# A change to a kernel

A Trainium2 kernel in raw Bass. Each change is traced through the code before it is run; then its result is given, and at the end why.

## The inputs

The reference program's inputs, by name, type and shape:

~~~text
x: float32 [4, 128, 512]
ctx_768: float32 [4, 2048, 384]
mask_BxS_bf1: bool [4, 128]
mask_BxS2_bf1: bool [4, 2048]
L0_xattn_Wq: float32 [512, 128]
L0_xattn_Wk: float32 [384, 128]
L0_xattn_Wv: float32 [384, 512]
L0_xattn_W_film_in: float32 [512, 1024]
L0_xattn_b_film_in: float32 [1024]
L0_xattn_W_film_out: float32 [512, 1024]
L0_xattn_b_film_out: float32 [1024]
L0_xattn_g_norm_in: float32 [512]
L0_xattn_b_norm_in: float32 [512]
L0_xattn_g_norm_out: float32 [512]
L0_xattn_b_norm_out: float32 [512]
L0_xattn_g_ffn: float32 [512]
L0_xattn_b_ffn: float32 [512]
L0_xattn_W1: float32 [512, 2048]
L0_xattn_b1: float32 [2048]
L0_xattn_W2: float32 [2048, 512]
L0_xattn_b2: float32 [512]
L0_xattn_log_dt: float32 [512]
L0_xattn_A_re: float32 [512, 64]
L0_xattn_A_im: float32 [512, 64]
L0_xattn_C_re: float32 [512, 64]
L0_xattn_C_im: float32 [512, 64]
L0_xattn_D_skip: float32 [512]
L0_xattn_mod_gate: float32 []
L0_attn_Wq: float32 [512, 512]
L0_attn_Wk: float32 [512, 512]
L0_attn_Wv: float32 [512, 512]
L0_attn_Wo: float32 [512, 512]
L0_ffn_gate_w: float32 [16, 512]
L0_ffn_w1: float32 [16, 512, 1024]
L0_ffn_w2: float32 [16, 1024, 512]
~~~

## The kernel

This version passes the check below. Parts that the changes do not touch are left out, as marked.

~~~python
import math
from contextlib import ExitStack
import numpy as np
import concourse.bass as bass
from concourse import mybir
P = 128
B, T, D = 4, 128, 512
G, DV = 2048, 384
XH, DH = 4, 32
TOPK = 32
NCH = 32
NST = 64
# ... lines 13 to 15 left out
KD = D // P
KV = DV // P
GC, GT = G // 512, G // P
NT = B * XH
LA, LB = 8, 16
# ... lines 21 to 35 left out
NPH, NSC = NT // 2, 5
# ... lines 37 to 48 left out
def shape_constants():
# ... lines 50 to 74 left out
    put("diag", (q[:, None] // LA % 4 == np.arange(4)[None, :]).astype(float))
# ... lines 76 to 87 left out
def build(nc, I, out, xrows, yrows, kdram):
# ... lines 89 to 91 left out
    with ctx:
# ... lines 93 to 98 left out
        S_ = Sems()
        X = sb("X", [P, B, D])
        XT = sb("XT", [P, B, D])
# ... lines 102 to 104 left out
        KA = sb("KA", [P, D])
        KP = sb("KP", [P, D])
        KB = sb("KB", [P, D])
        WQ = sb("WQ", [P, KD, P])
        WK = sb("WK", [P, KV, P])
        CCT = sb("CCT", [P, KV, B * T])
# ... lines 111 to 129 left out
        MG = sb("MG", [P, 1])
        DSK = sb("DSK", [P, KD])
        B1 = sb("B1", [P, HID // P])
        GFF = sb("GFF", [P, KD])
        BFF = sb("BFF", [P, KD])
        MV2 = sb("MV2", [P, B, 2])
        VE2 = sb("VE2", [P, B])
        RS2 = sb("RS2", [P, B])
        NB2 = sb("NB2", [P, B])
# ... lines 139 to 164 left out
        def at(off, *shape):
# ... lines 166 to 170 left out
            elif len(shape) == 3:
# ... lines 172 to 174 left out
        CXT = [at(6144, KV, 512), at(7680, KV, 512), at(0, KV, 512), at(1536, KV, 512)]
# ... lines 176 to 182 left out
        SA = [at(31744 + 512 * n, D) for n in range(4)] + [CCT[:, n, :] for n in range(3)] \
# ... lines 184 to 186 left out
        PM = at(31744, P, LA)
        PW = at(32768, P, LA)
        AL, UT, A1, A2 = (at(33792 + 512 * n, D) for n in range(4))
        ZA = at(35840, P, LA)
        MA = at(36864, P, LA)
        KRAW = QT[:, :].rearrange("p (a b) -> p a b", b=P)
        KTD, DTE, RDEN = KA, KA, KP
# ... lines 194 to 197 left out
        WV = at(11264, KV, D)
        WFI = [at(6144 + 2 * D * k, 2 * D) for k in range(KD)]
        WFO = [at(o, 2 * D) for o in (19456, 20480, 13312, 14336)]
        G_IN, B_IN = at(10240, D), at(10752, D)
        BFI, BFO = at(29696, 2, D), at(30720, 2, D)
        CTT, XL = at(15360, KD, B * T), at(17408, B, D)
# ... lines 204 to 220 left out
        H, HTL = CCT[:, 0:2, :].rearrange("p a b -> p (a b)"), CCT[:, 2, :]
# ... lines 222 to 224 left out
        Y = [XT[:, 0, :], XT[:, 1, :]]
        OWM, OWT = XT[:, 2, :], [XT[:, 3, :], KA[:, :]]
# ... lines 227 to 233 left out
        PS = ctx.enter_context(nc.psum_tensor("PS", [P, 8, 512], fp32))
        block = ctx.enter_context(nc.Block())
        class Chain:
            def __init__(self, eng, name):
                self.eng, self.sem, self.n = eng, S_[name], 0
            def __call__(self, ins):
                self.n += 1
                ins.then_inc(self.sem, 1)
                self.eng.wait_ge(self.sem, self.n)
        @block.sync
        def _(eng):
            def load(dst, src, sem):
                eng.dma_start(dst, src).then_inc(S_[sem], 16)
# ... lines 247 to 261 left out
            load(MU8[:, :].rearrange("p g -> p g"),
                 I["mask_ctx"].unsqueeze(0).broadcast_to([P // B, B, G]), "ld_mask")
# ... lines 264 to 273 left out
            load(MG[:, :], I["mod_gate"].partition_broadcast(P), "ld_small")
# ... lines 275 to 280 left out
            eng.dma_start(xrows[0:NSLOT, :].rearrange("(c p) d -> p c d", p=P),
                          ZRO.unsqueeze(1).broadcast_to([P, NXC, D])).then_inc(S_["st_zero"], 16)
# ... lines 283 to 296 left out
            eng.wait_ge(S_["s_ps"], GC * (NPH - 2))
            for k in range(KD):
                load(WFI[k], I["W_film_in"][k * P:(k + 1) * P, :], "ld_wfi")
            load(G_IN, I["g_in"].partition_broadcast(P), "ld_vin")
            load(B_IN, I["b_in"].partition_broadcast(P), "ld_vin")
            eng.wait_ge(S_["s_ps"], GC * NPH)
            load(WV[:, :, :], I["Wv"].rearrange("(k p) n -> p k n", p=P), "ld_wv")
# ... lines 304 to 308 left out
            eng.wait_ge(S_["masked"], NT - 2)
            for k in range(2):
                load(WFO[k], I["W_film_out"][k * P:(k + 1) * P, :], "ld_wfo")
            eng.wait_ge(S_["masked"], NT)
            for k in range(2, KD):
                load(WFO[k], I["W_film_out"][k * P:(k + 1) * P, :], "ld_wfo")
# ... lines 315 to 323 left out
            eng.wait_ge(S_["ct_ps"], KD + 1)
# ... lines 325 to 362 left out
        def _(eng):
# ... lines 364 to 367 left out
            def add_head(i):
# ... lines 369 to 371 left out
                eng.wait_ge(S_["masked"], i + 1)
# ... lines 373 to 391 left out
            def magnitudes(q):
                eng.wait_ge(S_["trig"], 2 * q + 1)
                eng.tensor_tensor(PM, ZA, MA, ALU.mult).then_inc(S_["pm"], 1)
                eng.wait_ge(S_["pm"], q + 1)
                for lo, hi in ((0, NST), (NST, 0)):
                    eng.dma_start(PW[hi:hi + NST], PM[lo:lo + NST]).then_inc(S_["swap"], 16)
# ... lines 398 to 401 left out
            def powers(q):
                eng.wait_ge(S_["swap"], 32 * (q + 1))
                a1, a2 = (v[:, q * P:(q + 1) * P].unsqueeze(2).broadcast_to([P, P, LA]) for v in (A1, A2))
                link(eng.tensor_tensor(PM, PM, a1, ALU.mult))
                link(eng.tensor_tensor(PW, PW, a2, ALU.mult))
                eng.tensor_tensor(PM, PM, PW, ALU.subtract).then_inc(S_["powers"], 1)
            def gains(b):
                eng.wait_ge(S_["xn"], b + 1)
                link(eng.tensor_tensor(XL[:, b, :], XL[:, b, :], G_IN, ALU.mult))
                eng.tensor_tensor(XL[:, b, :], XL[:, b, :], B_IN, ALU.add).then_inc(S_["xlg"], 1)
            def ratios():
                are, aim, cr, ci = (ABC[:, n, :] for n in range(4))
                tt, ts = eng.tensor_tensor, eng.tensor_scalar
                mul, add, sub = ALU.mult, ALU.add, ALU.subtract
# ... lines 416 to 423 left out
                link(tt(SA[1], SA[1], cr, sub))
                link(tt(SA[1], SA[1], RDEN[:, :], mul))
            def coefficients():
                tt, ts = eng.tensor_tensor, eng.tensor_scalar
                mul, add, sub = ALU.mult, ALU.add, ALU.subtract
# ... lines 429 to 439 left out
                link(tt(SA[2], SA[2], SA[4], sub))
                link(ts(A1, SA[2], c("sign"), 1.0, mul, mul))
                link(tt(SA[2], SA[0], SA[3], mul))
                link(tt(SA[4], SA[1], SA[6], mul))
                tt(A2, SA[2], SA[4], add).then_inc(S_["coef"], 1)
# ... lines 445 to 451 left out
            eng.wait_ge(S_["var"], 3)
            eng.tensor_tensor(RS2[:, :], VE2[:, :], c("mhalf"), ALU.pow).then_inc(S_["rstd"], 1)
            eng.wait_ge(S_["ld_mask"], 16)
            eng.tensor_scalar(MROW[:, :], MU8[:, :], -MASKED, MASKED, ALU.mult, ALU.add).then_inc(S_["mask_row"], 1)
            ratios()
            fractions(0)
            coefficients()
            for i in range(2, NT + 2):
                q, k = divmod(i, 4)
                if k == 0 and 1 <= q < 4:
                    powers(q - 1)
                add_head(i - 2)
                if k == 2 and 1 <= q < 4:
# ... lines 465 to 471 stand in the diff
                gains(b)
            eng.wait_ge(S_["gate"], 4)
            for b in range(B):
                eng.tensor_tensor(XT[:, b, :], XT[:, b, :], BFO[:, 1, :], ALU.add).then_inc(S_["xtb"], 1)
            eng.wait_ge(S_["ld_far"], 16)
            eng.tensor_scalar(IDB[:, :], ident, 1.0, None, ALU.mult).then_inc(S_["maskb"], 1)
            eng.tensor_scalar(CMB[:, :], c("causal"), 1.0, None, ALU.mult).then_inc(S_["maskb"], 1)
            eng.tensor_scalar(TRIB[:, :], c("tri"), 1.0, None, ALU.mult).then_inc(S_["maskb"], 1)
            for b in range(B):
                rstd(4 + b, b, b + 1)
            for b in range(B):
                rstd(8 + 2 * b, b, b + 1)
                rstd(9 + 2 * b, b, b + 1)
# ... lines 485 to 488 left out
            for b in range(B):
                for k in range(2):
                    eng.indirect_dma_start(xrows, bass.IndirectOffsetOnAxis(ap=SCU[:, b, k:k + 1], axis=0),
                                           XL[:, b, :], None).then_inc(S_["st_x"], 16)
# ... lines 493 to 501 left out
        def _(eng):
            link = Chain(eng, "act_chain")
            def columns(b, bank, ps, done):
                eng.wait_ge(S_[ps], b + 1)
                eng.activation(TT[:, :, b * T:(b + 1) * T], PS[:, bank, :].rearrange("p (a b) -> p a b", b=T),
                               ACT.Copy).then_inc(S_[done], 1)
            def context_keys(b, chunks):
                for k in chunks:
                    n = GC * b + k
                    eng.wait_ge(S_["kt_ps"], n + 1)
                    if k == 0 and b >= 2:
                        eng.wait_ge(S_["s_ps"], 2 * GC * (b - 1))
                    eng.activation(KT[b % 2][:, k * 512:(k + 1) * 512], PS[:, 4 + n % 2, :], ACT.Copy)\
                       .then_inc(S_["kt_sb"], 1)
            def scores(m, chunks):
                for k in chunks:
                    n = GC * m + k
                    eng.wait_ge(S_["s_ps"], n + 1)
                    for j in range(2):
                        i = 2 * m + j
                        if k == 0 and i >= NSC:
                            eng.wait_ge(S_["masked"], i - NSC + 1)
                        eng.activation(SC[i % NSC][:, k * 512:(k + 1) * 512], PS[:, 2 * (k % 2) + j, :], ACT.Copy)\
                           .then_inc(S_["s_sb"], 1)
            def exponentials(m):
                eng.wait_ge(S_["topk"], m + 1)
                pair = [(i, V32[:, i % 4, :], SM[:, i % 4, :]) for i in (2 * m, 2 * m + 1)]
                for i, v, a in pair:
                    link(eng.activation(a[:, 0:1], v[:, 0:1], ACT.Copy, scale=-SCALE))
                for i, v, a in pair:
                    link(eng.activation(EV[:, :], v, ACT.Exp, bias=a[:, 0:1], scale=SCALE, accum_out=a[:, 1:2]))
                for i, v, a in pair:
                    link(eng.activation(a[:, 2:3], a[:, 1:2], ACT.Ln, scale=float(XH)))
                for i, v, a in pair:
                    link(eng.activation(a[:, 3:4], a[:, 2:3], ACT.Identity, bias=a[:, 0:1], scale=-1.0))
                for i, v, a in pair:
                    if i >= 2:
                        eng.wait_ge(S_["added"], sums_until(i - 2))
                    eng.activation(W[i % 2], SC[i % NSC], ACT.Exp, bias=a[:, 3:4], scale=SCALE)\
                       .then_inc(S_["e_done"], 1)
            def attended_rows(b, part):
                for k in part:
                    eng.wait_ge(S_["at_ps"], 4 * b + k + 1)
                    if b and k == 0:
                        eng.wait_ge(S_["cc_ps"], b)
                    eng.activation(AT[:, 4 * k:4 * k + 4, :], PS[:, 5 + k % 2, :]
                                   .rearrange("p (a b) -> p a b", b=P), ACT.Copy).then_inc(S_["at_sb"], 1)
            def attended(b):
                eng.wait_ge(S_["cc_ps"], b + 1)
                eng.activation(CC[:, :], PS[:, 6, 0:DV], ACT.Copy, scale=TM[:, b:b + 1]).then_inc(S_["cc_sb"], 1)
                eng.wait_ge(S_["cct_ps"], b + 1)
                eng.activation(CCT[:, :, b * T:(b + 1) * T], PS[:, 6, 0:DV].rearrange("p (a b) -> p a b", b=P),
                               ACT.Copy).then_inc(S_["cct_sb"], 1)
# ... lines 555 to 577 stand in the diff
            def text_columns(b, bank):
                eng.wait_ge(S_["tr_ps"], b + 1)
                eng.activation(TT[:, :, b * T:(b + 1) * T], PS[:, bank, :].rearrange("p (a b) -> p a b", b=T),
                               ACT.Copy).then_inc(S_["tr_sb"], 1)
            eng.wait_ge(S_["ld_x"], 16)
            eng.dma_start(DTE[:, :], I["log_dt"].partition_broadcast(P)).then_inc(S_["ld_dt"], 16)
            for n, a in ((1, "A_im"), (0, "A_re")):
                for half in (0, NST):
                    eng.dma_start(ABC[half:half + NST, n, :], I[a]).then_inc(S_["ld_a"], 16)
            eng.wait_ge(S_["ld_dt"], 16)
            eng.activation(DTE[:, :], DTE[:, :], ACT.Exp).then_inc(S_["dt"], 1)
            context_keys(0, range(1))
            text_columns(0, 0)
            context_keys(0, range(1, 2))
            eng.wait_ge(S_["q_ps"], 1)
            eng.activation(QT[:, 0:T], PS[:, 6, 0:T], ACT.Copy).then_inc(S_["q_sb"], 1)
            eng.wait_ge(S_["ut"], 1)
            lag_turns(0)
            context_keys(0, range(2, 3))
            scores(0, range(2))
            eng.wait_ge(S_["phase"], 1)
            eng.activation(SA[4], AL, ACT.Tanh, scale=0.5).then_inc(S_["s4"], 1)
            eng.activation(SA[5], AL, ACT.Exp).then_inc(S_["s4"], 1)
            context_keys(0, range(3, 4))
            scores(0, range(2, 4))
            step_turns(0)
            eng.activation(SA[2], SA[2], ACT.Sin, scale=TWO_PI).then_inc(S_["s4"], 1)
            eng.activation(SA[3], SA[3], ACT.Sin, scale=TWO_PI).then_inc(S_["s4"], 1)
            eng.preload_act_table_set("natural_log_exp_and_others")
            for m in range(NPH + 1):
                q, late = divmod(m, 2)
                if 2 <= m:
                    exponentials(m - 1)
                if late:
                    if m + 1 < NPH:
                        scores(m + 1, (0, 1))
                    if q:
                        attended_rows(q - 1, (0, 1))
                    if m + 1 < NPH:
# ... lines 617 to 672 stand in the diff
                    last = eng.activation(TT[:, k, b * T:(b + 1) * T], PS[:, 5, k * P:(k + 1) * P], ACT.Identity,
                                          bias=BFF[:, k:k + 1], scale=GFF[:, k:k + 1])
                last.then_inc(S_["th_sb"], 1)
            for b in range(B):
                ffn_columns(b)
            eng.wait_ge(S_["x3"], B)
            for f in range(HID // P):
                eng.wait_ge(S_["f1_ps"], f + 1)
                eng.activation(GEL[:, f, :], PS[:, f % 8, :], ACT.Gelu, bias=B1[:, f:f + 1])\
                   .then_inc(S_["gelu"], 1)
            for b in range(3):
                columns(b, 4 + b % 2, "ta_ps", "ta_sb")
            def projected(n):
                a, u = PROJ[n]
                dst = {"q": QA, "k": KS, "v": VA}[a]
                eng.wait_ge(S_["qkv_ps"], n + 1)
                eng.activation(dst[:, u, :], PS[:, PROJ_BANK[n], :], ACT.Copy).then_inc(S_["qkv_sb"], 1)
            def exponents(u):
                for j in range(4):
                    eng.wait_ge(S_["a_shift"], 4 * u + j + 1)
                    eng.activation(PB[:, j, :], PB[:, j, :], ACT.Exp, scale=SCALE).then_inc(S_["a_exp"], 1)
            def row_reciprocals(u):
# ... lines 695 to 698 left out
                eng.activation(ARC, ARC, ACT.Exp, scale=-1.0).then_inc(S_["a_rec"], 1)
            def weights(u, part):
                for j in part:
# ... lines 702 to 704 left out
                    eng.activation(PBT[:, j, :], PS[:, 4 + j % 2, :], ACT.Copy).then_inc(S_["pt_sb"], 1)
# ... lines 706 to 733 left out
            for j in range(2):
                eng.wait_ge(S_["first_ps"], j + 1)
                eng.activation(XET[:, 2 * j:2 * j + 2, 0:FIRST], PS[:, j, 0:2 * FIRST]
                               .rearrange("p (a b) -> p a b", b=FIRST), ACT.Copy).then_inc(S_["first_sb"], 1)
# ... lines 738 to 745 left out
            for m in range(NPAIR):
# ... lines 747 to 752 left out
                eng.activation(yt, PS[:, 2, 0:256], ACT.Copy).then_inc(S_["y_sb"], 1)
# ... lines 754 to 762 left out
                eng.activation(y, PS[:, m % 2, :], ACT.Copy).then_inc(S_["y_sb"], 1)
# ... lines 764 to 769 left out
        def _(eng):
# ... lines 771 to 779 left out
            def normal(src, b, n, gain=None, bias=None, done=None):
                eng.wait_ge(S_["rstd"], n)
                last = eng.tensor_scalar(XL[:, b, :], src[:, b, :], MV[:, b, 0:1], RS[:, b:b + 1],
                                         ALU.subtract, ALU.mult)
                if gain is not None:
                    link(last)
                    link(eng.tensor_tensor(XL[:, b, :], XL[:, b, :], gain, ALU.mult))
                    last = eng.tensor_tensor(XL[:, b, :], XL[:, b, :], bias, ALU.add)
# ... lines 788 to 841 left out
            def masked(i):
                eng.wait_ge(S_["e_done"], i + 1)
                eng.scalar_tensor_tensor(out=W[i % 2], in0=SC[i % NSC], in1=W[i % 2],
                                         scalar=V32[:, i % 4, TOPK - 1:TOPK],
                                         op0=ALU.is_ge, op1=ALU.mult).then_inc(S_["masked"], 1)
# ... lines 847 to 850 left out
            def diagonal(q):
                eng.wait_ge(S_["g_ps"], q + 1)
                m = c("diag").unsqueeze(1).broadcast_to([P, P, 4])
                link(eng.tensor_tensor(GD.rearrange("p (a b) -> p a b", b=4),
                                       PS[:, 7, :].rearrange("p (a b) -> p a b", b=4), m, ALU.mult))
                eng.reduce_sum(RD[:, GRPS * q:GRPS * (q + 1), :],
                               GD.rearrange("p (a b c) -> p a b c", b=LB, c=4), AX.X).then_inc(S_["diag"], 1)
# ... lines 858 to 865 left out
            for b in range(B):
                eng.wait_ge(S_["rstd"], min(b, 1) + first)
                eng.tensor_scalar(XT[:, b, :], X[:, b, :], MV[:, b, 0:1], RS[:, b:b + 1],
                                  ALU.subtract, ALU.mult).then_inc(S_["xt"], 1)
            count[0] += 1
            for b in range(B):
                eng.wait_ge(S_["xt"], b + 1)
                link(eng.bn_stats(out=BN[:, b, :], in_=XT[:, b, :]))
# ... lines 874 to 880 left out
            mul, add, sub = ALU.mult, ALU.add, ALU.subtract
            link(tt(UT, DTE[:, :], aim, mul))
            ts(UT, UT, 1.0 / (2 * math.pi), None, mul).then_inc(S_["ut"], 1)
            link(tt(AL, DTE[:, :], are, mul))
            eng.wait_ge(S_["ut"], 1)
            link(ts(SA[0], UT, 0.5, None, mul))
            link(ts(SA[1], SA[0], ROUND, -ROUND, add, add))
            link(tt(SA[2], SA[0], SA[1], sub))
            link(ts(SA[1], UT, ROUND, -ROUND, add, add))
            tt(SA[3], UT, SA[1], sub).then_inc(S_["phase"], 1)
            link(tt(RDEN[:, :], are, are, mul))
            link(tt(SA[6], aim, aim, mul))
            link(tt(RDEN[:, :], RDEN[:, :], SA[6], add))
            link(ts(RDEN[:, :], RDEN[:, :], 0.5, None, mul))
            eng.reciprocal(RDEN[:, :], RDEN[:, :]).then_inc(S_["rden"], 1)
# ... lines 896 to 901 stand in the diff
                if i < NT:
                    chunk_maxima(i)
                if i == 1:
# ... lines 905 to 910 stand in the diff
                    diagonal(q - 1)
                if i < NT:
                    threshold(i)
                if i % 2 and i < NT:
                    settle(i // 2)
# ... lines 916 to 937 stand in the diff
            for b in range(B):
                eng.wait_ge(S_["xf_ps"], b + 1)
                link(tt(U[0], PS[:, 2, :], KA[:, :], mul))
                link(tt(U[1], PS[:, 3, :], KB[:, :], mul))
                link(tt(U[0], U[0], U[1], sub))
                link(tt(U[2], PS[:, 2, :], KB[:, :], mul))
                link(tt(U[3], PS[:, 3, :], KP[:, :], mul))
                tt(U[2], U[2], U[3], add).then_inc(S_["yf"], 1)
                if b:
                    normal(XT, b - 1, 3 + b, done="xl")
                if b + 1 < B:
                    modulate(b + 1)
                eng.wait_ge(S_["fo_ps"], b + 1)
# ... lines 951 to 955 left out
                tt(XT[:, b, :], XT[:, b, :], U[1], add).then_inc(S_["x3"], 1)
                eng.wait_ge(S_["x3"], b + 1)
                stats(XT, b)
            normal(XT, 3, 7, done="xl")
            eng.wait_ge(S_["ld_vec"], 16 * len(VECS))
            for b in range(B):
                link(tt(XT[:, b, :], XT[:, b, :], VEC["b2"], add))
            for b in range(B):
                eng.wait_ge(S_["f2_ps"], b + 1)
                tt(XT[:, b, :], XT[:, b, :], PS[:, b, :], add).then_inc(S_["f2_sb"], 1)
                eng.wait_ge(S_["f2_sb"], b + 1)
                normal(XT, b, stats(XT, b), VEC["g_out"], VEC["b_out"])
                link(tt(X[:, b, :], X[:, b, :], XL[:, b, :], add))
                normal(X, b, stats(X, b), done="xl")
            def shift(u):
                for j in range(4):
# ... lines 972 to 977 left out
                    tt(PB[:, j, :].rearrange("p (a b) -> p a b", b=T), s,
                       WM[:, j, :].unsqueeze(2).broadcast_to([P, B, T]), sub).then_inc(S_["a_shift"], 1)
# ... lines 980 to 993 left out
            for b in range(B):
# ... lines 995 to 997 left out
                if b >= 2:
# ... lines 999 to 1001 left out
                    for k in range(2):
                        link(tt(OH[:, r, k, :], c("expert").unsqueeze(1).broadcast_to([P, n, E]),
                                I8F[:, r, k:k + 1].broadcast_to([P, n, E]), ALU.is_equal))
# ... lines 1005 to 1009 left out
            for x, lo, w in ((0, 0, CAP), (1, CAP, CAP), (2, 2 * CAP, TAIL)):
                tt(OHF[:, :, lo:lo + w], c("slot")[:, 1:w + 1].unsqueeze(1).broadcast_to([P, B, w]),
                   RT[:, :, x:x + 1].broadcast_to([P, B, w]), ALU.is_equal).then_inc(S_["ohf"], 1)
# ... lines 1013 to 1019 left out
            link(eng.scalar_tensor_tensor(out=SC2[:, :, :], in0=SL[:, :, :], scalar=-1.0, in1=spare, op0=add, op1=sub))
# ... lines 1021 to 1028 left out
            link(tt(WT2[:, :, :], V8[:, :, 0:2], WS[:, :, 0:1].broadcast_to([P, B, 2]), mul))
            link(tt(WT2[:, :, :], WT2[:, :, :], OKW[:, :, :], mul))
            for x in range(2):
# ... lines 1032 to 1034 left out
                link(tt(WT2[:, :, :], WT2[:, :, :], LW[:, :, :], sub))
# ... lines 1036 to 1071 left out
        def _(eng):
            mm = eng.matmul
            def tr(dst, src, rows=P, **kw):
                return eng.transpose(dst, src, c("ident", rows)[:, 0:rows])
            def text_columns(b, bank):
                eng.wait_ge(S_["xt"], b + 1)
                for k in range(KD):
                    last = tr(PS[:, bank, k * P:(k + 1) * P], XT[:, b, k * P:(k + 1) * P])
                last.then_inc(S_["tr_ps"], 1)
            def queries(lo, hi):
                eng.wait_ge(S_["tr_sb"], hi)
                for k in range(KD):
                    last = mm(PS[:, 6, lo * T:hi * T], WQ[:, k, :], TT[:, k, lo * T:hi * T],
                              start=k == 0, stop=k == KD - 1)
                last.then_inc(S_["q_ps"], 1)
            def columns(b, bank, xl, done):
                eng.wait_ge(S_["xl"], xl + b + 1)
                for k in range(KD):
                    last = tr(PS[:, bank, k * P:(k + 1) * P], XL[:, b, k * P:(k + 1) * P])
                last.then_inc(S_[done], 1)
            def context_keys(b, chunks):
                for k in chunks:
                    n = GC * b + k
                    slot = n if n < 4 else n % 2
                    eng.wait_ge(S_[f"ld_cxt{slot}"], 16 * (n // 2 if n >= 4 else 1) if slot < 2 else 16)
                    if n >= 2:
                        eng.wait_ge(S_["kt_sb"], n - 1)
                    for j in range(KV):
                        last = mm(PS[:, 4 + n % 2, :], WK[:, j, :], CXT[slot][:, j, :],
                                  start=j == 0, stop=j == KV - 1)
                    last.then_inc(S_["kt_ps"], 1)
            def scores(m, chunks):
                b = m // 2
                t = slice(b * T, (b + 1) * T)
                eng.wait_ge(S_["q_sb"], 1 + min(b, 1))
                for k in chunks:
                    n, cols = GC * m + k, slice(k * 512, k * 512 + 512)
                    eng.wait_ge(S_["kt_sb"], GC * b + k + 1)
                    if n >= 2:
                        eng.wait_ge(S_["s_sb"], 2 * (n - 1))
                    for j in range(2):
                        h = 2 * (m % 2) + j
                        r = slice(DH * h, DH * h + DH)
                        mm(PS[:, 2 * (k % 2) + j, :], QT[r, t], KT[b % 2][r, cols], start=True, stop=False)
                    for j in range(2):
                        h = 2 * (m % 2) + j
                        r = slice(DH * h, DH * h + B)
                        last = mm(PS[:, 2 * (k % 2) + j, :], SELB[r, b:b + 1].broadcast_to([B, P]), MROW[r, cols], start=False, stop=True)
                    last.then_inc(S_["s_ps"], 1)
            def attended_rows(b, part):
                eng.wait_ge(S_["added"], 3 * (b + 1))
                eng.wait_ge(S_["kt_sb"], GC * min(b + 3, B))
                eng.wait_ge(S_["cct_sb"], b)
                for k in part:
                    if k >= 2:
                        eng.wait_ge(S_["at_sb"], 4 * b + k - 1)
                    for g in range(4):
                        n = 4 * k + g
                        last = tr(PS[:, 5 + k % 2, g * P:(g + 1) * P], DS[:, n * P:(n + 1) * P])
                    last.then_inc(S_["at_ps"], 1)
            def context_rows(b):
                eng.wait_ge(S_["at_sb"], 4 * (b + 1))
                for g in range(GT):
                    if g % 4 == 0:
                        eng.wait_ge(S_[f"ld_ctx{g // 4}"], 16 * (b + 1))
                    last = mm(PS[:, 6, 0:DV], AT[:, g, :], CTX[:, g, :], start=g == 0, stop=g == GT - 1)
                last.then_inc(S_["cc_ps"], 1)
            def attended(b):
                eng.wait_ge(S_["cc_sb"], b + 1)
                for k in range(KV):
                    last = tr(PS[:, 6, k * P:(k + 1) * P], CC[:, k * P:(k + 1) * P])
                last.then_inc(S_["cct_ps"], 1)
            def lags(q):
                eng.wait_ge(S_["powers"], q + 1)
                eng.wait_ge(S_["steps"], q + 1)
                if q:
                    eng.wait_ge(S_["diag"], q)
                for g in range(GRPS):
                    for j in range(4):
                        d = slice(16 * g + 4 * j, 16 * g + 4 * j + 4)
                        last = mm(PS[32 * j:32 * j + 32, 7, 64 * g:64 * g + 64],
                                  PM[:, d, :].rearrange("p m a -> p (m a)"), ZT[:, :, d], start=True, stop=True)
                last.then_inc(S_["g_ps"], 1)
            eng.wait_ge(S_["ld_wk"], 16)
            context_keys(0, range(1))
            eng.wait_ge(S_["ld_c"], 16)
            text_columns(0, 0)
            context_keys(0, range(1, 2))
            eng.wait_ge(S_["ld_w"], 16)
            queries(0, 1)
            context_keys(0, range(2, 3))
            eng.wait_ge(S_["selb"], 1)
            eng.wait_ge(S_["mask_row"], 1)
            scores(0, range(2))
            context_keys(0, range(3, 4))
            scores(0, range(2, 4))
            for m in range(NPH + 1):
                q, late = divmod(m, 2)
                if late:
                    if m + 1 < NPH:
                        scores(m + 1, (0, 1))
                    if q:
                        attended_rows(q - 1, (0, 1))
                    if m + 1 < NPH:
                        scores(m + 1, (2, 3))
                    if q:
                        attended_rows(q - 1, (2, 3))
                        context_rows(q - 1)
                else:
# ... lines 1181 to 1186 stand in the diff
                        eng.wait_ge(S_["kt_sb"], 2 * GC)
                        for b in range(1, B):
                            if b == 3:
                                eng.wait_ge(S_["tr_sb"], 2)
                            text_columns(b, (5, 7)[b % 2])
# ... lines 1192 to 1213 stand in the diff
                for n, m in enumerate(("fxa", "fxb")):
                    last = mm(PS[:, 2 + n, :], c(m), XL[:, b, :], start=True, stop=True)
                last.then_inc(S_["xf_ps"], 1)
            def inverse(b):
                eng.wait_ge(S_["yf"], b + 1)
                eng.wait_ge(S_["x3"], b)
                mm(PS[:, 4, :], c("ga"), U[0], start=True, stop=False)
                mm(PS[:, 4, :], c("gb"), U[2], start=False, stop=True).then_inc(S_["y_ps"], 1)
            eng.wait_ge(S_["ld_wv"], 16)
            eng.wait_ge(S_["cct_sb"], 3)
            eng.wait_ge(S_["s_sb"], 2 * GC * NPH)
            for k in range(KD):
                for j in range(KV):
                    last = mm(PS[:, k, 0:3 * T], WV[:, j, k * P:(k + 1) * P], CCT[:, j, 0:3 * T],
                              start=j == 0, stop=j == KV - 1)
# ... lines 1229 to 1256 stand in the diff
            for b in range(1, B):
                transform(b)
                if b + 1 < B:
                    film_in(b + 1)
                film_out(b)
                inverse(b)
                if b >= 2:
                    eng.wait_ge(S_["th_sb"], b - 1)
                columns(b - 1, 5, 0, "th_ps")
            def up(f, lo, hi):
                for k in range(KD):
                    last = mm(PS[:, f % 8, lo * T:hi * T], W1[:, k, f * P:(f + 1) * P], TT[:, k, lo * T:hi * T],
                              start=k == 0, stop=k == KD - 1)
                return last
            eng.wait_ge(S_["th_sb"], 3)
            eng.wait_ge(S_["yf"], B)
            eng.wait_ge(S_["ld_w1"], 16)
            for f in range(2):
                up(f, 0, 3)
            columns(3, 5, 0, "th_ps")
            eng.wait_ge(S_["x3"], B)
            eng.wait_ge(S_["th_sb"], B)
            for f in range(HID // P):
                if f >= 8:
                    eng.wait_ge(S_["gelu"], f - 7)
# ... lines 1282 to 1284 left out
            for b in range(B):
                for f in range(HID // P):
                    last = mm(PS[:, b, :], GEL[:, f, b * T:(b + 1) * T], W2[:, f, :], start=f == 0, stop=f == HID // P - 1)
# ... lines 1288 to 1292 left out
            def project(n):
# ... lines 1294 to 1296 left out
                for k in range(KD):
                    if a == "v":
                        last = mm(PS[:, PROJ_BANK[n], :], TT[:, k, u * P:(u + 1) * P], WTR[:, 2, k, :],
                                  start=k == 0, stop=k == KD - 1)
                    else:
                        last = mm(PS[:, PROJ_BANK[n], :], WTR[:, "qk".index(a), k, u * P:(u + 1) * P], TT[:, k, :],
# ... lines 1303 to 1314 left out
            def block_scores(u):
                eng.wait_ge(S_["qkv_sb"], 5 if u == 0 else 6 + 2 * u)
                for j in range(4):
                    if u:
                        eng.wait_ge(S_["a_shift"], 4 * u - 3 + j)
                    mm(PS[:, j, :].rearrange("p (a b) -> p a b", b=T), IDB[:, :],
                       CMB[:, :].unsqueeze(1).broadcast_to([P, B, T]), start=True, stop=False)
                for b in range(B):
                    t = slice(b * T, (b + 1) * T)
                    for j in range(4):
                        r = slice(DH * j, DH * j + DH)
                        last = mm(PS[:, j, t], QA[r, u, t], KS[r, u, t], start=False, stop=b == B - 1)
                        if b == B - 1:
                            last.then_inc(S_["as_ps"], 1)
            def block_transposes(u, part):
                for j in part:
# ... lines 1331 to 1337 left out
            def output(b, ks):
# ... lines 1339 to 1341 left out
                for k in ks:
                    last = mm(PS[:, b, :], AO[:, k, t], WTR[:, 3, k, :], start=k == 0, stop=k == KD - 1)
                if ks[-1] == KD - 1:
                    last.then_inc(S_["o_ps"], 1)
            def block_values(u):
# ... lines 1347 to 1350 left out
                for b in range(B):
                    t = slice(b * T, (b + 1) * T)
                    for j in range(4):
                        r, h = slice(DH * j, DH * j + DH), 4 * u + j
                        mm(PS[r, 6, t], VA[:, b, DH * h:DH * h + DH], PBT[:, j, t], start=True, stop=True)
                for j in range(4):
                    r = slice(DH * j, DH * j + DH)
                    last = mm(PS[r, 7, :], c("ones")[:, 0:DH], PBT[:, j, :], start=True, stop=True)
# ... lines 1359 to 1388 left out
            def gate(b):
                eng.wait_ge(S_["tm_sb"], b + 1)
                for k in range(KD):
                    last = mm(PS[:, 6 + b // 3, b % 3 * E:(b % 3 + 1) * E], TT[:, k, b * T:(b + 1) * T], GWT[:, k, :],
# ... lines 1393 to 1402 left out
            for b in range(B):
                for j in range(b + 1):
                    last = mm(PS[:, 6, b * E:(b + 1) * E], TRIB[:, :] if j == b else ONEB[:, :], PICK[:, j, :],
# ... lines 1406 to 1414 left out
            def pair_up(m):
# ... lines 1416 to 1422 left out
                for j in range(2):
                    for k in range(KD):
                        for q in range(4):
                            x, at_ = q // 2, a + CAP * (q // 2) + 32 * (q % 2)
                            mm(PS[32 * q:32 * q + 32, 4 + j, :], XET[:, k, at_:at_ + 32],
                               w[:, x, k, 512 * j:512 * j + 512], start=k == 0, stop=k == KD - 1)
                for k in range(KD):
                    for q in range(4):
                        x, j, at_ = q // 2, q % 2, a + CAP * (q // 2) + ROWS
                        last = mm(PS[32 * q:32 * q + 32, 6, :], XET[:, k, at_:at_ + 32],
                                  w[:, x, k, 512 * j:512 * j + 512], start=k == 0, stop=k == KD - 1)
                last.then_inc(S_["m1_ps"], 1)
            def pair_down(m):
# ... lines 1436 to 1440 left out
                for f in range(F // P):
                    for q in range(4):
                        x, n = q // 2, q % 2
                        at_ = ROWS * x + 32 * (f // 4)
                        last = mm(PS[32 * q:32 * q + 32, 2, 0:256], HTT[:, f % 4, at_:at_ + 32],
                                  w[:, x, f, 256 * n:256 * n + 256], start=f == 0, stop=f == F // P - 1)
                last.then_inc(S_["mt_ps"], 1)
                for f in range(F // P):
                    for q in range(4):
                        last = mm(PS[32 * q:32 * q + 32, m % 2, :], HT[:, f, 32 * q:32 * q + 32], w[:, q // 2, f, :],
# ... lines 1451 to 1453 left out
            for j in range(2):
                for x in range(2):
                    k = 2 * j + x
                    for b in range(B):
                        last = mm(PS[:, j, x * FIRST:(x + 1) * FIRST], XL[:, b, k * P:(k + 1) * P], OHF[:, b, :],
# ... lines 1459 to 1482 left out
            bank = (4, 5, 3, 7)
            eng.wait_ge(S_["y_sb"], 2 * NPAIR - 1)
            for b in range(B):
                for n in range(2):
                    mm(PS[:, bank[b], 256 * n:256 * n + 256], OWT[n][:, b * T:(b + 1) * T], YT[(NPAIR - 1) % 2],
                       start=n == 0, stop=False)
            eng.wait_ge(S_["y_sb"], 2 * NPAIR)
            for b in range(B):
                mm(PS[:, bank[b], :], OWM[:, b * T:(b + 1) * T], Y[(NPAIR - 1) % 2], start=False, stop=True)\
# ... lines 1492 to 1502 left out
def kernel(**inputs):
# ... lines 1504 to 1529 left out
    kdram = nc.dram_tensor("s4d_kernel", (D, LA * LB), _mybir.dt.float32, kind="Internal").ap()
# ... lines 1531 to 1533 left out
~~~

## The check

Each version is built for the chip and then run in the instruction-level simulator with its race detector on. The run must end, and the outputs must be finite and agree with the reference within bounds. A version can fail by a data race, a semaphore race, a deadlock, NaN or inf, wrong values, a read of memory that it has not written, or a refusal by the build. The simulator fills memory that was never written with NaN and refuses most reads of bytes that still belong to an earlier tile.

## Change 1, to the kernel above

~~~diff
--- before.py
+++ after.py
@@ -465,7 +465,7 @@
                     fractions(q)
                 if k == 3 and q < 4:
                     magnitudes(q)
-                if i == NT - 1:
+                if i == NT:
                     eng.wait_ge(S_["ld_vin"], 32)
                     gains(0)
             for b in range(1, B):
@@ -555,23 +555,28 @@
             def lag_turns(q):
                 ut = UT[:, q * P:(q + 1) * P]
                 if q:
-                    eng.wait_ge(S_["g_ps"], q)
+                    eng.wait_ge(S_["pm"], q)
                 for k in range(LA):
                     eng.activation(ZA[:, :, k], ut, ACT.Identity, bias=c("off1"), scale=float(LB * k))
             def step_turns(q):
                 ut = UT[:, q * P:(q + 1) * P]
+                if q:
+                    eng.wait_ge(S_["g_ps"], q)
                 for k in range(LB):
                     last = eng.activation(ZT[:, k, :], ut, ACT.Identity, bias=c("off1"), scale=float(k))
                 last.then_inc(S_["turn"], 1)
-            def powers(q):
-                al = AL[:, q * P:(q + 1) * P]
+            def sines(q):
                 eng.wait_ge(S_["frac"], 2 * q + 2)
                 link(eng.activation(ZA, ZA, ACT.Sin, scale=TWO_PI))
                 link(eng.activation(ZT, ZT, ACT.Sin, scale=TWO_PI))
                 eng.preload_act_table_set("natural_log_exp_and_others")
+            def lag_sizes(q):
+                al = AL[:, q * P:(q + 1) * P]
                 for k in range(LA):
                     last = eng.activation(MA[:, :, k], al, ACT.Exp, scale=float(LB * k))
                 last.then_inc(S_["trig"], 1)
+            def step_sizes(q):
+                al = AL[:, q * P:(q + 1) * P]
                 for k in range(LB):
                     last = eng.activation(MGN[:, k, :], al, ACT.Exp, scale=float(k))
                 last.then_inc(S_["trig"], 1)
@@ -617,56 +622,63 @@
                         scores(m + 1, (2, 3))
                     if q:
                         attended_rows(q - 1, (2, 3))
-                    if q < 4:
-                        powers(q)
+                    if q:
+                        sines(q)
+                    lag_sizes(q)
+                    if q:
+                        step_sizes(q)
                     if q == 3:
                         attended(2)
-                        eng.wait_ge(S_["nb"], 1)
-                        eng.wait_ge(S_["masked"], NT - 3)
-                        for b in range(B):
-                            eng.activation(XL[:, b, :], XT[:, b, :], ACT.Identity, bias=NB2[:, b:b + 1],
-                                           scale=RS2[:, b:b + 1]).then_inc(S_["xn"], 1)
-                else:
-                    for part in ((0, 1), (2, 3)):
-                        if m + 1 < NPH:
-                            scores(m + 1, part)
-                        if m == 0 and part[0]:
-                            exponentials(0)
-                        if q + 1 < B:
-                            context_keys(q + 1, part)
+                elif m < NPH:
+                    if m == 2:
+                        step_sizes(0)
+                    scores(m + 1, (0, 1))
+                    if q + 1 < B:
+                        context_keys(q + 1, (0, 1))
+                    scores(m + 1, (2, 3))
+                    if q:
+                        lag_turns(q)
+                        step_turns(q)
+                    else:
+                        exponentials(0)
+                    if q + 1 < B:
+                        context_keys(q + 1, (2, 3))
                     if m == 0:
                         for b in range(1, B):
                             text_columns(b, (5, 7)[b % 2])
+                        sines(0)
                         eng.wait_ge(S_["q_ps"], 2)
                         eng.activation(QT[:, T:B * T], PS[:, 6, T:B * T], ACT.Copy).then_inc(S_["q_sb"], 1)
                     if m == 2:
                         eng.wait_ge(S_["ld_small"], 16 * 7)
                         link(eng.activation(TM[:, :], TM8[:, :], ACT.Copy))
-                    if 2 <= q < 4:
+                    if q >= 2:
                         attended(q - 2)
-                    if 1 <= q < 4:
-                        lag_turns(q)
-                        step_turns(q)
             eng.wait_ge(S_["masked"], NT - 4)
             for k in range(KD):
                 eng.wait_ge(S_["ct_ps"], k + 1)
                 eng.activation(CTT[:, k, 0:3 * T], PS[:, k, 0:3 * T], ACT.Copy, scale=MG[:, 0:1])\
                    .then_inc(S_["ct_sb"], 1)
+            eng.wait_ge(S_["nb"], 1)
+            eng.wait_ge(S_["masked"], NT - 3)
+            for b in range(B):
+                eng.activation(XL[:, b, :], XT[:, b, :], ACT.Identity, bias=NB2[:, b:b + 1],
+                               scale=RS2[:, b:b + 1]).then_inc(S_["xn"], 1)
             eng.wait_ge(S_["ld_bf"], 32)
             for v in (BFI, BFO):
                 eng.activation(v[:, 0, :], v[:, 0, :], ACT.Identity, bias=c("one"), scale=MG[:, 0:1])\
                    .then_inc(S_["gate"], 1)
                 eng.activation(v[:, 1, :], v[:, 1, :], ACT.Copy, scale=MG[:, 0:1]).then_inc(S_["gate"], 1)
+            eng.wait_ge(S_["kt2_ps"], 1)
+            eng.activation(KTD[:, :], PS[:, 5, :], ACT.Copy).then_inc(S_["ktd"], 1)
             attended_rows(3, range(4))
             attended(3)
-            eng.wait_ge(S_["kt2_ps"], 1)
-            eng.activation(KTD[:, :], PS[:, 5, :], ACT.Copy).then_inc(S_["ktd"], 1)
-            eng.wait_ge(S_["ct_ps"], KD + 1)
-            eng.activation(CTT[:, :, 3 * T:B * T], PS[:, 0, :].rearrange("p (a b) -> p a b", b=T),
-                           ACT.Copy, scale=MG[:, 0:1]).then_inc(S_["ct_sb"], 1)
             eng.wait_ge(S_["spec_ps"], 1)
             for dst, bank in ((KA, 4), (KP, 5), (KB, 7)):
                 eng.activation(dst[:, :], PS[:, bank, :], ACT.Copy).then_inc(S_["spec"], 1)
+            eng.wait_ge(S_["ct_ps"], KD + 1)
+            eng.activation(CTT[:, :, 3 * T:B * T], PS[:, 5, :].rearrange("p (a b) -> p a b", b=T),
+                           ACT.Copy, scale=MG[:, 0:1]).then_inc(S_["ct_sb"], 1)
             def ffn_columns(b):
                 eng.wait_ge(S_["th_ps"], b + 1)
                 for k in range(KD):
@@ -896,6 +908,12 @@
             eng.wait_ge(S_["rstd"], 3)
             eng.scalar_tensor_tensor(out=NB2[:, :], in0=MV2[:, :, 0], scalar=-1.0, in1=RS2[:, :], op0=mul, op1=mul)\
                .then_inc(S_["nb"], 1)
+            def last_powers():
+                eng.wait_ge(S_["swap"], 32 * 4)
+                a1, a2 = (v[:, 3 * P:4 * P].unsqueeze(2).broadcast_to([P, P, LA]) for v in (A1, A2))
+                link(tt(PM, PM, a1, mul))
+                link(tt(PW, PW, a2, mul))
+                tt(PM, PM, PW, sub).then_inc(S_["powers"], 1)
             link(eng.memset(FT[:, :], 0.0))
             for i in range(NT + 2):
                 q, k = divmod(i, 4)
@@ -905,6 +923,8 @@
                     whole(0)
                 if k == 2 and 1 <= q < 4:
                     whole(q)
+                if i == NT:
+                    last_powers()
                 if 2 <= i < NT + 2:
                     masked(i - 2)
                 if k == 3 and q:
@@ -916,22 +936,15 @@
             def modulate(b):
                 xl = XL[:, b, :]
                 eng.wait_ge(S_["xlg"], b + 1)
-                eng.wait_ge(S_["fi_ps"], b + 1)
+                eng.wait_ge(S_["fi_ps"], 2 * b + 1)
                 link(tt(US, PS[:, 0, :], BFI[:, 0, :], add))
                 link(tt(xl, xl, US, mul))
+                eng.wait_ge(S_["fi_ps"], 2 * b + 2)
                 link(tt(xl, PS[:, 1, :], xl, add))
                 tt(xl, xl, BFI[:, 1, :], add).then_inc(S_["x2"], 1)
-            def last_powers():
-                eng.wait_ge(S_["swap"], 32 * 4)
-                a1, a2 = (v[:, 3 * P:4 * P].unsqueeze(2).broadcast_to([P, P, LA]) for v in (A1, A2))
-                link(tt(PM, PM, a1, mul))
-                link(tt(PW, PW, a2, mul))
-                tt(PM, PM, PW, sub).then_inc(S_["powers"], 1)
-            last_powers()
-            eng.wait_ge(S_["powers"], 4)
+            diagonal(3)
             eng.wait_ge(S_["gate"], 4)
             modulate(0)
-            diagonal(3)
             eng.wait_ge(S_["ld_k"], 16)
             tt(KRAW[:, :, 0], KRAW[:, :, 0], DSK[:, :], add).then_inc(S_["kraw"], 1)
             eng.wait_ge(S_["spec"], 3)
@@ -1181,6 +1194,8 @@
                     for part in ((0, 1), (2, 3)):
                         if m + 1 < NPH:
                             scores(m + 1, part)
+                        if part[0] and 1 <= q < 4:
+                            lags(q - 1)
                         if q + 1 < B:
                             context_keys(q + 1, part)
                     if m == 0:
@@ -1192,22 +1207,22 @@
                         queries(1, B)
                     if q >= 2:
                         attended(q - 2)
-                    if 1 <= q < 4:
-                        lags(q - 1)
-            def film(b, w, bank, sem):
+            def film(b, w, bank, sem, halves):
                 for j in range(2):
                     for k in range(KD):
                         last = mm(PS[:, bank + j, :], CTT[:, k, b * T:(b + 1) * T], w[k][:, j * D:(j + 1) * D],
                                   start=k == 0, stop=k == KD - 1)
-                last.then_inc(S_[sem], 1)
+                    if j or halves:
+                        last.then_inc(S_[sem], 1)
             def film_in(b):
                 if b:
                     eng.wait_ge(S_["x2"], b)
-                eng.wait_ge(S_["ct_sb"], KD if b < 1 else KD + 1)
-                film(b, WFI, 0, "fi_ps")
+                eng.wait_ge(S_["ct_sb"], KD if b < 3 else KD + 1)
+                film(b, WFI, 0, "fi_ps", True)
             def film_out(b):
+                eng.wait_ge(S_["ct_sb"], KD if b < 3 else KD + 1)
                 eng.wait_ge(S_["x3"], b)
-                film(b, WFO, 6, "fo_ps")
+                film(b, WFO, 6, "fo_ps", False)
             def transform(b):
                 eng.wait_ge(S_["x2"], b + 1)
                 eng.wait_ge(S_["yf"], b)
@@ -1229,28 +1244,28 @@
                 last.then_inc(S_["ct_ps"], 1)
             eng.wait_ge(S_["ld_far"], 16)
             eng.wait_ge(S_["ld_wfi"], 16 * KD)
+            lags(3)
             film_in(0)
-            lags(3)
             transform(0)
-            attended_rows(3, range(4))
-            context_rows(3)
-            attended(3)
             eng.wait_ge(S_["kraw"], 1)
             for k in range(KD):
                 last = tr(PS[:, 5, k * P:(k + 1) * P], KRAW[:, k, :])
             last.then_inc(S_["kt2_ps"], 1)
-            eng.wait_ge(S_["cct_sb"], B)
-            for k in range(KD):
-                for j in range(KV):
-                    last = mm(PS[:, 0, k * T:(k + 1) * T], WV[:, j, k * P:(k + 1) * P], CCT[:, j, 3 * T:B * T],
-                              start=j == 0, stop=j == KV - 1)
-            last.then_inc(S_["ct_ps"], 1)
             eng.wait_ge(S_["ktd"], 1)
+            attended_rows(3, range(4))
+            context_rows(3)
             for m, bank in (("fxa", 4), ("fkp", 5), ("fkb", 7)):
                 last = mm(PS[:, bank, :], c(m), KTD[:, :], start=True, stop=True)
             last.then_inc(S_["spec_ps"], 1)
+            attended(3)
             film_in(1)
+            eng.wait_ge(S_["cct_sb"], B)
             eng.wait_ge(S_["spec"], 3)
+            for k in range(KD):
+                for j in range(KV):
+                    last = mm(PS[:, 5, k * T:(k + 1) * T], WV[:, j, k * P:(k + 1) * P], CCT[:, j, 3 * T:B * T],
+                              start=j == 0, stop=j == KV - 1)
+            last.then_inc(S_["ct_ps"], 1)
             eng.wait_ge(S_["ld_wfo"], 16 * KD)
             film_out(0)
             inverse(0)
~~~

### Trace

1. The diff, hunk by hunk.
 - GpSimd: `gains(0)` moves from `i == NT - 1` (15) to `i == NT` (16). It touches XL, `xn`, `xlg`.
 - ScalarE helpers: `lag_turns` waits `pm` in place of `g_ps`, `step_turns` gains the `g_ps` wait, and `powers` is split into `sines`, `lag_sizes`, `step_sizes` (ZA, ZT, MA, MGN, `trig`).
 - ScalarE loop: the even branch is limited to `m < NPH`, the turns come before the second context keys, and the `xn` writes move after the CTT writes.
 - ScalarE tail: KTD is copied before `attended_rows(3)`. The last CTT copy moves behind the spectra and reads bank 5 in place of bank 0.
 - VectorE: `last_powers` moves to `i == NT`, `diagonal(3)` goes before `modulate(0)`, and `fi_ps` is counted in halves.
 - TensorE loop: `lags(q-1)` moves between scores and context keys.
 - TensorE films: `fi_ps` rises twice per film, and the `ct_sb` wait is KD for b < 3.
 - TensorE tail: `lags(3)`, film 0, transform 0, kt2, attended rows 3, spectra, `attended(3)`, film 1, then the last `ct_ps` group in bank 5.

2. Do ZA and MA stay safe under the `pm` wait? `magnitudes(q)` reads both in `tensor_tensor(PM, ZA, MA, ALU.mult).then_inc(S_["pm"], 1)`. `lag_turns(1)` waits `pm` 1, `lag_turns(3)` waits 3, and each `lag_sizes(q)` comes later on the same queue. The `pm` increments are exactly the reads that have to finish, so this closes.

3. Do ZT, MGN and PM stay safe? `step_turns(q)` waits `g_ps` q before raising `turn`, so `frac`, `sines(q)`, `trig` and the next PM write all come after `lags(q-1)`. `lags` itself waits `steps` and `powers`. The lines of `fractions` and `whole` are left out, but `turn` still rises only after both waits.

4. Does `trig` keep its numbers? m=1 gives `lag_sizes(0)` = 1 and m=2 gives `step_sizes(0)` = 2. m=3 gives 3 and 4, m=5 gives 5 and 6, m=7 gives 7 and 8. All come from one queue, and `magnitudes(q)` waits 2q+1.

5. Can the new order deadlock at m=2? ScalarE runs `exponentials(1)`, `step_sizes(0)`, both halves of scores(3), then waits `pm` 1 and `g_ps` 1. `exponentials(1)` needs the sum of heads 0 and 1, which GpSimd makes at i=3 before `magnitudes(0)`. TensorE reaches `lags(0)` after scores(3): chunk 15 needs `s_sb` 28, supplied by the (0,1) copies. `powers(0)` runs at GpSimd i=4 before `add_head(2)`. The second context keys come after `lags` on TensorE and after `step_turns` on ScalarE, so nothing is circular.

6. A middle and a late trip. At m=4 `lags(1)` needs `diag` 1 (VectorE i=7) and `powers` 2 (GpSimd i=8), with `trig` 4 given at m=3. At m=6 `lags(2)` needs `powers` 3 (i=12) and `diag` 2 (i=11), both reachable. At m=7 `sines(3)` needs `frac` 8 from i=14, where masked(12) uses an exponential issued at the start of m=7. At m=8 ScalarE has only `exponentials(7)`; the skipped branch held no other work there.

7. `last_powers` at VectorE i=16 waits `swap` 128, from `magnitudes(3)` at GpSimd i=15, which waits `trig` 7 given at m=7. Could its `powers` increment meet the wait for 3? `swap` 128 lies behind `trig` 7, `frac`, `turn` 4, `g_ps` 3 and so behind `lags(2)`, which already passed `powers` 3. It could not.

8. `gains(0)` at i=16 waits `xn` 1. ScalarE gives that after `exponentials(7)`, the four `ct_ps` groups and `masked` 13. Those need head 13 added (i=15), not head 15 (i=17). XL keeps its `nb` and `masked` waits.

9. Half films: `film_in(0)` raises `fi_ps` to 1 after bank 0 and 2 after bank 1; `modulate(0)` waits 1 then 2, `modulate(3)` waits 7 then 8. `film_in(1)` waits `x2` 1, which follows both bank reads. The counts match.

10. Tail banks. kt2 uses bank 5 after `at_sb` 12; `ktd` 1 guards `attended_rows(3)`; `context_rows(3)` waits `at_sb` 16, which frees bank 5 for the `fkp` spectrum. Bank 7 is free because `kraw` follows `diagonal(3)` on VectorE. The last `ct_ps` group writes bank 5 after `spec` 3, so its predecessor has been read.

11. Film operands: CTT columns 0 to 3T are written by the first four `ct_sb` increments, so the KD wait for b = 0, 1, 2 covers the data. Film 3 waits KD + 1. The data dependence is met.

12. Who orders the ScalarE read of bank 5, `eng.activation(CTT[:, :, 3 * T:B * T], PS[:, 5, :]...)`, before the next bank 5 write? After the ct group TensorE runs `film_out(0)` (waits `ct_sb` 4, `x3` 0) and `inverse(0)`. Trip b=1 runs `transform(1)` (`x2` 2, `yf` 1), `film_in(2)` (`ct_sb` 4), `film_out(1)` (`ct_sb` 4, `x3` 1), `inverse(1)` (`yf` 2, `x3` 1), then `columns(b - 1, 5, 0, "th_ps")`, which waits only `xl` 1. The `th_sb` wait begins at b >= 2.

13. Could `xl` 1 carry the order indirectly? It comes from VectorE `normal(XT, 0, 4, done="xl")`, behind `rstd` from GpSimd, `x3` 1, `yf` 2, `xf_ps` 2, `fo_ps` 1. From ScalarE these reach back to `spec` 3 and `gate` 4, both issued before the bank 5 copy. The copy's own increment, `ct_sb` 5, is first waited by TensorE in `film_in(3)`, at b=2. The `ct_ps` wait of the sync queue shows the matmuls done, not the copy. Before the change `film_in(1)` waited KD + 1, which covered the old bank. The first transposes into bank 5 are therefore unordered with the copy. The Trainium skill's PSUM page says two engines on one bank and quadrant collide and nothing in hardware arbitrates.

14. Weighing: the loop reordering keeps its guards, and no deadlock or count error shows. The lost order on bank 5 is present on every schedule, although in time the copy would usually be long finished, so values would probably be right. A race detector working from waits should report the ScalarE read against the TensorE write. Left-out lines could only help if `xl` 1 depended on `ct_sb` 5, and no printed line suggests so. The forecast is a data race.

Verdict before the run: it fails with a data race (chance of passing: 17 in 100).

### Result

The version failed with a data race.

~~~text
PsumBankConflict: PSUM bank conflict (core 0): PE WRITE(PS) and the earlier Activation READ(PS) both use PSUM bank 5, partitions 0-31, and nothing orders them: the earlier instruction is Activation instruction #418 and engine PE is only synchronized with Activation instructions through #417.
Prior Instruction I-1151 : ACT Activation wait:S[ct_ps]>=5 out=[dt.float32@AR_set+15744:[[37888, 128], [512, 4], [1, 128]]] in=[dt.float32@PS_set+2560:[[4096, 128], [1, 512]], 0, dt.float32@MG_set:[[1, 128], [1, 1]], 0] func=ActivationFunctionType.Copy  update:S[ct_sb]++1
Current Instruction I-4480 :  PE Matmult wait:S[xl]>=1 out=[dt.float32@PS_set+2560:[[4096, 128], [1, 128]]] in=[dt.float32@CST_set:[[1495, 128], [1, 128]], dt.float32@AR_set+17408:[[37888, 128], [1, 128]]] start_tensor_calc=True stop_tensor_calc=True is_transpose=True tile_size=(128, 128) tile_position=(0, 0) 
~~~

## Trying a fix

Steps 12 and 13 found this. Activation #418 is the last CTT copy, I-1151, reading bank 5 and raising `ct_sb` to 5. I-4480 is the first transpose of `columns(0, 5, 0, "th_ps")`, after only `xl` 1. TensorE needs `ct_sb` KD + 1 there.

~~~diff
--- before.py
+++ after.py
@@ -1278,4 +1278,6 @@
                 if b >= 2:
                     eng.wait_ge(S_["th_sb"], b - 1)
+                else:
+                    eng.wait_ge(S_["ct_sb"], KD + 1)
                 columns(b - 1, 5, 0, "th_ps")
             def up(f, lo, hi):
~~~

The wait names the copy's own increment, so bank 5 is free before the first transpose; later trips wait `th_sb`. The copy needs only `spec_ps` and `ct_ps` 5, both raised earlier by TensorE, so no cycle forms, and no count changes. The remaining risk is a hidden second fault, likely in left-out sync lines that may still count `fi_ps` once per film. The printed tail banks look ordered, so a pass is favoured. Chance of passing: 81 in 100.

The patched version passed the check.

The pass confirms that this wait closes the last open order in the check; the patched version was not run on a chip. It adds only the missing order: after `inverse(1)` the first transposes now wait for the copy, and the reordering that the change set out to make stays. "The copy needs only `spec_ps` and `ct_ps` 5" is too narrow: its queue also passes `kt2_ps` 1 and `cct_ps` 4, both met earlier. The doubt about left-out sync lines was a guess.

## Why change 1 failed

The deciding rule comes from the message and the Trainium skill's PSUM page: two engines on one bank and quadrant must be ordered. In the passing kernel the last `ct_ps` group used bank 0, and the following `film_in(1)` waited for `KD + 1`. The change moved both the bank and that wait.

On a chip the order is equally missing. The PSUM page says a collision is not arbitrated and colliding reads mostly return wrong data. The long chain before `xl` 1 makes an overlap unlikely; not run.

The trace in hindsight. The forecast of a data race was right. Steps 12 and 13 decided it and hold, though the list in step 12 leaves out `ld_wfo` 64 and the waits of `inverse(0)`, none of which covers the copy. Steps 3 and 7 leaned on the left-out lines of `fractions` and `whole`, and step 13 on the partly unprinted path to `xl` 1. The patched version keeps the reordered loop, the split helpers and the half counts of `fi_ps`, so the doubts of steps 2 to 11 are settled for the check, not for the chip. Step 14's remark that values would probably be right was not tested by any run.

To carry over. When a PSUM result moves to another bank and a wait on its copy-out is loosened for consumers that do not need the data, check whether that wait also freed the bank. Find the next access to the same bank and quadrant by another engine, and check that a wait before it, direct or through a chain of other waits, orders it after the copy.
